# A change to a kernel

A Trainium2 kernel in raw Bass. Each change is traced through the code before it is run; then its result is given, and at the end why.

## The inputs

The reference program's inputs, by name, type and shape:

~~~text
x: float32 [1250, 512]
src: int32 [40000]
dst: int32 [40000]
edge_weight: float32 [40000]
L0_gnn_W_self: float32 [512, 512]
L0_gnn_W_neigh: float32 [512, 512]
L0_gnn_bias: float32 [512]
L0_gnn_gamma: float32 [512]
L0_gnn_beta: float32 [512]
L0_mix_Wq: float32 [512, 512]
L0_mix_bq: float32 [512]
L0_mix_Wk: float32 [512, 512]
L0_mix_bk: float32 [512]
L0_mix_Wv: float32 [512, 512]
L0_mix_bv: float32 [512]
L0_mix_Wo: float32 [512, 512]
L0_mix_bo: float32 [512]
L0_mix_W1: float32 [512, 256]
L0_mix_b1: float32 [256]
L0_mix_W2: float32 [256, 512]
L0_mix_b2: float32 [512]
L0_mix_g1: float32 [512]
L0_mix_be1: float32 [512]
L0_mix_g2: float32 [512]
L0_mix_be2: float32 [512]
L0_ffn_Wg: float32 [512, 16]
L0_ffn_bg: float32 [16]
L0_ffn_We: float32 [16, 512, 512]
L0_ffn_be: float32 [16, 512]
L1_gnn_W_conv: float32 [512, 128]
L1_gnn_b_conv: float32 [128]
L1_gnn_W_lin: float32 [128, 512]
L1_gnn_b_lin: float32 [512]
L1_mix_Wq: float32 [512, 512]
L1_mix_bq: float32 [512]
L1_mix_Wk: float32 [512, 512]
L1_mix_bk: float32 [512]
L1_mix_Wv: float32 [512, 512]
L1_mix_bv: float32 [512]
L1_mix_Wo: float32 [512, 512]
L1_mix_bo: float32 [512]
L1_mix_temperature: float32 [1]
L1_ffn_ln_g: float32 [512]
L1_ffn_ln_b: float32 [512]
L1_ffn_w_r: float32 [8, 512]
L1_ffn_b_r: float32 [8]
L1_ffn_W1: float32 [8, 512, 2048]
L1_ffn_b1: float32 [8, 2048]
L1_ffn_W2: float32 [8, 2048, 512]
L1_ffn_b2: float32 [8, 512]
~~~

## The kernel

This version passes the check below. Parts that the changes do not touch are left out, as marked.

~~~python
import math
from contextlib import ExitStack, contextmanager
import concourse.bass as bass
from concourse import mybir
ALU = mybir.AluOpType
ACT = mybir.ActivationFunctionType
F32 = mybir.dt.float32
F32R = mybir.dt.float32r
I32 = mybir.dt.int32
U32 = mybir.dt.uint32
BF16 = mybir.dt.bfloat16
AX_X = mybir.AxisListType.X
P = 128
D = 512
KD = D // P
NODES = 1250
NT = 125
T = NODES // NT
# ... lines 19 to 33 left out
DST = NB * BUCKET
# ... lines 35 to 43 left out
EXPERTS = 8
DFF = 2048
GCN = 128
SLOT_TILES = (2 * NODES + EXPERTS * (P - 1)) // P
class Steps:
    def __init__(self, engine, semaphore):
        self.engine, self.semaphore = engine, semaphore
        self.before, self.done, self.round, self.per_round = 0, 0, None, 0
# ... lines 52 to 60 left out
    def link(self, instruction):
        self.step(instruction)
        self.settle()
    @contextmanager
    def rounds(self, n, per_round):
        self.before, self.done = self.before + self.done, 0
# ... lines 67 to 70 left out
        self.before, self.done, self.round = self.before + n * per_round, 0, None
# ... lines 72 to 128 left out
class Norm:
# ... lines 130 to 143 left out
    def variance(self, nc, steps, t=None):
# ... lines 145 to 157 left out
        steps.link(v.reciprocal(rstd, std))
# ... lines 159 to 169 left out
class Positions:
    def __init__(self, nc, m, qkv, work, work2, turned, mixed_w, k_sum, q_sum, kv_t, banks):
# ... lines 172 to 177 left out
        for buffer in (work[:].rearrange("p u d -> p (u d)"), work2[:].rearrange("p u d -> p (u d)"),
                       turned[:].rearrange("p u k n -> p (u k n)")):
            pieces += [buffer[:, i * EP:(i + 1) * EP] for i in range(3)]
# ... lines 181 to 185 left out
        self.before, self.ones = m.sb("before_h", [P, P], BF16), m.sb("ones_h", [P, P], BF16)
# ... lines 187 to 195 left out
        self.ps = banks.rearrange("p (u j) n -> p u j n", u=2)
        self.ps_total = banks[0:NB, 0, 0:EP]
        self.ps_first, self.ps_table = banks[0:NB, 1, 0:1], banks[0:1, 2, 0:NG]
        names = ("padded dst_loaded loaded made filled zeroed hot_made totalled grouped offset past_made tabled base_made base_stored "
                 "base_loaded placed taken slots_made chain")
# ... lines 201 to 215 left out
    def constants(self, nc, pool, g):
        s = self.s
        nc.gpsimd.memset(self.fill, -1.0).then_inc(s["made"], 1)
        nc.gpsimd.memset(self.ones[:], 1.0).then_inc(s["made"], 1)
        nc.gpsimd.memset(g.ones[:], 1.0).then_inc(s["made"], 1)
        pool.wait_ge(s["made"], 3)
        nc.gpsimd.affine_select(out=self.before[:], in_=self.ones[:], compare_op=ALU.is_gt, fill=0.0, base=0,
                                pattern=[[1, P]], channel_multiplier=-1).then_inc(s["made"], 1)
        nc.gpsimd.affine_select(out=g.before[:], in_=g.ones[:], compare_op=ALU.is_gt, fill=0.0, base=0,
# ... lines 225 to 244 left out
    def mark(self, nc, dve, c):
        s, v, r = self.s, nc.vector, slice(0, P)
# ... lines 247 to 255 left out
    def record(self, nc, dve, c, g):
        s, v, r = self.s, nc.vector, slice(0, P)
# ... lines 258 to 271 left out
    def bases(self, nc, dve, c, g):
# ... lines 273 to 290 left out
        v.tensor_copy(g.group_offset[0:1, :], self.table).then_inc(s["taken"], 2)
# ... lines 292 to 297 left out
    def ranks(self, nc, dve, c, g):
        s, v, r = self.s, nc.vector, slice(0, P)
        for n in range(SECTIONS):
            at = slice(n * SECTION, (n + 1) * SECTION)
# ... lines 302 to 307 left out
            v.reduce_sum(rank.rearrange("p (j e) -> p j e", j=BANKS), self.chosen[r].rearrange("p j b e -> p j e b"),
                         AX_X).then_inc(s["taken"], 1)
            dve.wait_ge(s["taken"], n + 3)
# ... lines 311 to 317 left out
    def count(self, pe, g):
# ... lines 319 to 321 left out
        for e in range(EP):
            last = pe.matmul(self.ps_total[:, e:e + 1], self.hot[0:P, :, e], self.ones[0:P, 0:1], start=True, stop=True)
# ... lines 324 to 327 left out
        pe.matmul(self.ps_table, g.ones[0:NB, 0:1], self.past, start=True, stop=True).then_inc(s["tabled"], 1)
        pe.wait_ge(s["base_loaded"], 16)
        for n in range(SECTIONS):
            pe.wait_ge(s["taken"], n + 1 if n > 1 else 2)
            for j in range(BANKS):
                out = self.ps[0:P, n % 2, j, 0:NB * BANK].rearrange("p (b e) -> p b e", b=NB)
                pe.matmul(out, self.before[0:P, 0:P], self.section(self.hot[0:P], n, j), start=True, stop=False)
                last = pe.matmul(out, self.ones[0:2, 0:P], self.section(self.base_row, n, j), start=False, stop=True)
            last.then_inc(s["placed"], 1)
class Shared:
    def __init__(self, nc, stack):
        m = Memory(nc, stack)
        self.x, self.xn = None, m.sb("xn_rows", [P, T, D])
        self.ones, self.ident = m.sb("ones", [P, P]), m.sb("ident", [P, P])
        self.before, self.iota = m.sb("before", [P, P]), m.sb("iota", [P, ONE_HOT])
# ... lines 343 to 356 left out
def load_matrix(sp, buffer, matrix, arrived):
    sp.dma_start(buffer[:], matrix.rearrange("(k p) n -> p k n", p=P)).then_inc(arrived, 16)
def load_row(sp, buffer, vector, arrived):
    sp.dma_start(buffer[:], vector.partition_broadcast(P)).then_inc(arrived, 16)
# ... lines 361 to 365 left out
        part = self.arena[:, self.used:self.used + size]
# ... lines 367 to 372 left out
def flow_attention(nc, A, g, arena):
    with ExitStack() as stack:
# ... lines 375 to 385 left out
        rows = {n: m.sb(n, [P, D]) for n in ("bq", "bk", "bv", "be1")}
        rows["b2"] = b2
        after = Cut(arena[:, 2 * T * DST + T * D:])
        for n in ("bo", "g1", "g2", "be2"):
# ... lines 390 to 397 left out
        banks = m.psum("banks", [P, 8, D])
        ps_t = banks[:, 0:2, :]
        ps_a, ps_b, ps_c, ps_k, ps_q = (banks[:, i, :] for i in range(2, 7))
        ps_e = banks[:, 7, 0:HEADS]
        positions = Positions(nc, m, qkv, work, work2, turned, mixed_w, k_sum, q_sum, kv_t, banks[:])
# ... lines 403 to 410 left out
        late_turned, late_bank = k[:, 0:2, 0:KD * NT], banks[:, 7, 0:KD * NT]
# ... lines 412 to 415 left out
        def _(sp):
# ... lines 417 to 419 left out
            for n in ("g1", "be1", "bq", "bk", "bv", "g2", "be2", "bo", "b2"):
                load_row(sp, rows[n], A["L0_mix_" + n], s["weights"])
            load_row(sp, beta, A["L0_gnn_beta"], s["weights"])
# ... lines 423 to 432 left out
            load_row(sp, rows["bq"], A["L0_gnn_bias"], s["late_weights"])
# ... lines 434 to 461 left out
        def _(dve):
            v = nc.vector
            c = Steps(dve, s["chain"])
            r = slice(0, NT)
# ... lines 466 to 493 left out
            def dots(sink_to, source_to):
                with c.rounds(T // 2, 8) as j:
# ... lines 496 to 500 left out
                    for u in range(2):
                        t = j * 2 + u
                        for buf, to in ((work, sink_to), (work2, source_to)):
                            c.step(v.reduce_sum(tile(to, t), heads(buf[r, u, :]), AX_X))
# ... lines 505 to 513 left out
            c.step(v.reciprocal(sink[r], sink[r]))
            c.link(v.reciprocal(source[r], source[r]))
# ... lines 516 to 540 left out
            c.link(v.reciprocal(e_sum[r, :], ps_e[r, :]))
# ... lines 542 to 551 left out
            def attended(t, u):
                dve.wait_ge(s["d_done"], t + 3)
                c.link(v.tensor_tensor(work2[r, u, :], out(ps_b), rows["bo"][r, :], ALU.add))
# ... lines 555 to 660 left out
        def _(pe):
            for n in ("turned_out", "v_done", "scaled_used", "w_used", "d_turned", "d_done", "f_turned", "h_done", "f_done"):
                pe.sem_inc(s[n], 2)
            pe.sem_inc(s["q_out"], 1)
            pe.sem_inc(s["k_out"], 1)
            pe.sem_inc(s["v_out"], 1)
            pe.sem_inc(s["d_out"], 1)
            pe.sem_inc(s["f_out"], 1)
            pe.sem_inc(s["h_ready"], 2)
# ... lines 670 to 672 left out
            ones = g.ones[0:NT, :]
# ... lines 674 to 690 left out
            def add_sums(t, u):
                pe.wait_ge(s["q_ready"], t + 1)
                pe.matmul(ps_q, ones, tile(q, t), start=is_tile(t, 0), stop=is_tile(t, T - 1))
                pe.wait_ge(s["k_ready"], t + 1)
                last = pe.matmul(ps_k, ones, tile(k, t), start=is_tile(t, 0), stop=is_tile(t, T - 1))
# ... lines 696 to 698 left out
            def side(t):
# ... lines 700 to 709 left out
                for n, (ps, weight) in enumerate(((ps_a, w["Wq"]), (ps_b, w["Wk"]))):
# ... lines 711 to 715 left out
                    if n == 1:
                        last = pe.matmul(ps[0:NT, :], g.ones[0:1, 0:NT], rows["bq"][0:1, :], start=False, stop=True)
# ... lines 718 to 720 left out
            def add_scaled(t, u):
                pe.wait_ge(s["scaled_ready"], t * 2 + 2)
                pe.matmul(ps_q, ones, work[0:NT, u, :], start=is_tile(t, 0), stop=is_tile(t, T - 1))
                pe.matmul(ps_k, ones, work2[0:NT, u, :], start=is_tile(t, 0),
                          stop=is_tile(t, T - 1)).then_inc(s["scaled_used"], 1)
                if is_tile(t, T - 1):
                    pe.wait_ge(s["scaled_used"], T + 2)
                    pe.sem_inc(s["sums2_done"], 1)
# ... lines 729 to 732 left out
            def products(t, u):
                pe.wait_ge(s["w_ready"], t + 1)
                pe.matmul(ps_e, ones, tile(share, t), start=is_tile(t, 0), stop=is_tile(t, T - 1))
# ... lines 736 to 740 left out
                if is_tile(t, T - 1):
                    pe.wait_ge(s["w_used"], T + 2)
                    pe.sem_inc(s["kv_done"], 1)
# ... lines 744 to 755 left out
            def late_side(t, part):
# ... lines 757 to 768 left out
                if part == 1:
                    last = pe.matmul(ps[0:NT, :], g.ones[0:1, 0:NT], rows["bq"][0:1, :], start=False, stop=True)
# ... lines 771 to 808 left out
def adjacency(nc, A, g, x, arena):
# ... lines 810 to 812 left out
    with ExitStack() as stack:
# ... lines 814 to 834 left out
        def _(sp):
# ... lines 836 to 841 left out
            load_row(sp, arena[:, late:late + D], A["L0_gnn_gamma"], arrived)
# ... lines 843 to 902 left out
        def _(pe):
            pe.sem_inc(used, BUFS)
            pe.sem_inc(added, BUFS)
# ... lines 906 to 941 left out
def inverse_square_root(v, c, out, value, half_i, y, off):
    c.link(v.tensor_scalar(half_i, value.bitcast(I32), 1, None, ALU.logical_shift_right))
    c.link(v.tensor_scalar(y.bitcast(I32), half_i, -1.0, ROOT_SEED, ALU.mult, ALU.add))
    for constant in (3.0, 12.0, 768.0):
        c.link(v.tensor_tensor(off, y, value, ALU.mult))
        c.link(v.tensor_tensor(off, off, y, ALU.mult))
        c.link(v.scalar_tensor_tensor(y, off, -constant, y, ALU.add, ALU.mult))
    c.link(v.tensor_scalar(out, y, -1.0 / 8192, None, ALU.mult))
class Scalars:
    def __init__(self, m, name):
        self.stats, self.both = m.sb(name + "_stats", [P, 2, 6]), m.sb(name + "_both", [P, T, 2])
        self.value, self.y, self.off = (m.sb(f"{name}_{n}", [P, 2]) for n in ("value", "y", "off"))
        self.half_i = m.sb(name + "_half_i", [P, 2], I32)
        self.roots, self.lift = m.sb(name + "_roots", [P, T, 2]), m.sb(name + "_lift", [P, T])
    def mean(self, t):
        return self.both[0:NT, t, 0:1]
    def rstd(self, t):
        return self.roots[0:NT, t, 0:1]
    def second(self, t):
        return self.roots[0:NT, t, 1:2]
    def moments(self, v, c, x, t):
        c.link(v.bn_stats(self.stats[0:NT, t % 2, :], x))
        c.link(v.bn_aggr(self.both[0:NT, t, :], self.stats[0:NT, t % 2, :]))
    def one_root(self, v, c, t):
        value, y, off, half_i = (a[0:NT, 0:1] for a in (self.value, self.y, self.off, self.half_i))
        c.link(v.tensor_scalar(value, self.both[0:NT, t, 1:2], LN_EPS, None, ALU.add))
        c.link(v.tensor_scalar(half_i, value.bitcast(I32), 1, None, ALU.logical_shift_right))
        c.link(v.tensor_scalar(y.bitcast(I32), half_i, -1.0, ROOT_SEED, ALU.mult, ALU.add))
        for constant in (3.0, 12.0, 768.0):
            c.link(v.tensor_scalar(off, y, value, y, ALU.mult, ALU.mult))
            c.link(v.tensor_scalar(y, off, -constant, y, ALU.add, ALU.mult))
        c.link(v.tensor_scalar(self.rstd(t), y, -1.0 / 8192, None, ALU.mult))
    def take(self, v, c, x, t):
        self.moments(v, c, x, t)
        self.one_root(v, c, t)
    def take_twice(self, v, c, x, t):
        self.moments(v, c, x, t)
        c.step(v.tensor_scalar(self.value[0:NT, 0:1], self.both[0:NT, t, 1:2], LN_EPS, None, ALU.add))
        c.link(v.tensor_scalar(self.value[0:NT, 1:2], self.both[0:NT, t, 1:2], 1.0 + LN_EPS, LN_EPS * LN_EPS, ALU.mult, ALU.add))
# ... lines 981 to 987 stand in the diff
TURNS = ([("gate_w", 0)] + [("gate", t) for t in range(T)] + [("b1", 0)] + [("ln", t) for t in range(T)]
         + [("value", 0), ("value", 1), ("value", 2)]
         + [turn for t in range(T) for turn in ((("value", t + 3), ("row", t)) if t + 3 < T else (("row", t),))])
TURN = {key: n for n, key in enumerate(TURNS)}
def scatter_rows(nc, g, choices):
    for i in choices:
        n, t = divmod(i, T)
        nc.gpsimd.indirect_dma_start(
            g.slot_rows, bass.IndirectOffsetOnAxis(ap=g.slots[0:NT, n, t:t + 1], axis=0),
            g.xn[0:NT, t, :], None).then_inc(g.rows_scattered, 16)
def turned_in(nc, out, turned, x):
    for k in range(KD):
        last = nc.scalar.activation(out[:, k, :], turned[:, k, :], ACT.Identity, bias=x.ln_b[:, k:k + 1], scale=x.ln_g[:, k:k + 1])
    return last
def nodes(nc, A, g, x, arena, weights, counts, h):
    with ExitStack() as stack:
        m = Memory(nc, stack, "no_")
        def at(first, *shape):
            size = math.prod(shape)
            part = arena[:, first:first + size]
            if len(shape) == 2:
                return part.rearrange("p (a b) -> p a b", a=shape[0])
            return part
        late = 2 * T * DST + T * D
        expert, gamma = at(late, KD, D), at(late, D)
        gate_w, gate_t = at(late + 2 * D, D), at(late + 3 * D, KD, EXPERTS_0)
        early = T * DST
        wq, wk, wv, wo = (at(early + i * KD * D, KD, D) for i in range(4))
        w_conv, w_lin = at(early + 16 * D, KD, GCN), at(early + 17 * D, D)
        bq, bk, bv, b_lin, bo = (at(early + (18 + i) * D, D) for i in range(5))
        sums = m.sb("sums", [P, 2 * DST])
        in_sum = sums[:].rearrange("p (m n) -> p m n", m=2)
        conv = sums[:, 0:T * GCN].rearrange("p (t n) -> p t n", t=T)
        agg_t = sums[:, T * GCN:T * GCN + NODES]
        spans = [slice(i * KD * NT, min((i + 1) * KD * NT, NODES)) for i in range(-(-T // KD))]
        past = sums[:, 800:800 + SLOT_TILES * EXPERTS].rearrange("p (s e) -> p s e", e=EXPERTS)
        marks = sums[:, 2 * DST - T * P:].rearrange("p (t n) -> p t n", t=T)
        up_to = sums[:, 1016:1016 + EXPERTS * T].rearrange("p (e t) -> p e t", e=EXPERTS)
        same_expert = sums[:, 1096:1096 + EXPERTS * T].rearrange("p (e t) -> p e t", e=EXPERTS)
        before_less_all = sums[:, 2 * DST - T * P:2 * DST - T * P + NT]
        normed, turned = m.sb("normed", [P, 2, D]), m.sb("turned", [P, 2, KD * NT])
        qw, kw, both = m.sb("qw", [P, 2, D]), m.sb("kw", [P, 2, D]), m.sb("both", [P, D])
        scaled, turned_row, b1_rows, conv_spread = kw, qw, both[:, 0:P], both[:, P:2 * P]
        be = x.turned[:].rearrange("p k n -> p (k n)")
        in_degree, degree, positive, guess, root_y, root_off = (
            m.sb(n, [P, T]) for n in ("in_degree", "degree", "positive", "guess", "root_y", "root_off"))
        half_i = m.sb("half_i", [P, T], I32)
        gate_b, logit = x.gate_b, m.sb("logit", [EXPERTS_0, 1])
        spread = qw[0:EXPERTS_0, 0, 0:P]
        shifted, odds0 = m.sb("shifted", [P, EXPERTS_0]), m.sb("odds0", [P, EXPERTS_0])
        top0, total, best = m.sb("top0", [P, 8]), m.sb("total", [P, 1]), m.sb("best", [P, 8], U32)
        b_conv, temperature = m.sb("b_conv", [P, 1]), m.sb("temperature", [P, 1])
        small = [m.sb(f"small{i}", [P, T, HEADS]) for i in range(8)]
        qk, q_sum, k_sum, sink, alloc, comp, scale, tmp = small
        logits, equal, place, chosen, slot, _, *pick = small
        router, router_b = m.sb("router", [P, KD, EXPERTS]), m.sb("router_b", [P, EXPERTS])
        top = [m.sb("top_a", [P, T]), m.sb("top_b", [P, T])]
        least, odds = m.sb("least", [P, T]), m.sb("odds", [P, T])
        first_low, chosen_slot, gate_of = guess, (root_y, root_off), (degree, in_degree)
        in_tiles, ends, first_slot = (m.sb(n, [P, EXPERTS]) for n in ("in_tiles", "ends", "first_slot"))
        spare, last_tile = sums[:, 1200:1200 + 2 * T].rearrange("p (n t) -> p n t", n=2), total
        in_tiles_i, tile_expert = m.sb("in_tiles_i", [P, EXPERTS], I32), m.sb("tile_expert", [P, SLOT_TILES])
# ... lines 1050 to 1056 stand in the diff
                 "logits_done order_ready picked counted odds_in odds2_ready slots_ready marked first_turned "
                 "chain")
        s = {n: m.sem(n) for n in names.split()}
        r = slice(0, NT)
        block = stack.enter_context(nc.Block())
        def turn_bank(key):
            return banks[:, 4 + TURN[key] % 2, :]
        def y_bank(t):
            return banks[0:NT, (0, 7)[t % 2], :]
        @block.sync
        def _(sp):
            sp.dma_start(g.x[0:NT], g.own.rearrange("(t p) d -> p t d", p=NT)).then_inc(s["own_in"], 16)
            sp.dma_start(b1_rows, A["L1_ffn_b1"].rearrange("e (f p) -> (e f) p", p=P)).then_inc(s["tail_in"], 16)
            load_matrix(sp, router, A["L1_ffn_w_r"], s["tail_in"])
            load_row(sp, router_b, A["L1_ffn_b_r"], s["tail_in"])
# ... lines 1072 to 1083 stand in the diff
                sp.dma_start(expert[:, k, :], A["L0_ffn_We"][bass.ds(e, 1)].squeeze(0)[k * P:(k + 1) * P, :]).then_inc(s[f"expert_in{k}"], 16)
            sp.dma_start(be, A["L0_ffn_be"][bass.ds(e, 1)].squeeze(0).partition_broadcast(P)).then_inc(s["fetched"], 16)
            load_matrix(sp, wo, A["L1_mix_Wo"], s["rest_in"])
            for buffer, name in ((x.ln_g, "ln_g"), (x.ln_b, "ln_b")):
                sp.dma_start(buffer[:], A["L1_ffn_" + name].rearrange("(k p) -> p k", p=P),
                             allow_slow_non_contiguous=True).then_inc(s["rest_in"], 16)
            sp.wait_ge(s["agg_done"], len(spans))
            x.load(sp, 0, 0)
            sp.wait_ge(s["rows_made"], T)
            sp.wait_ge(s["out_done"], T)
            x.load(sp, 1, 1)
            sp.wait_ge(s["tail_in"], 16 * 5)
        @block.gpsimd
        def _(pool):
            total = in_sum[r, 0, MID:]
            for b in range(1, T):
                if b > 1:
                    pool.wait_ge(s["half_summed"], b - 1)
                nc.gpsimd.tensor_tensor(total, total if b > 1 else counts[r, 0, MID:], counts[r, b, MID:],
                                        ALU.add).then_inc(s["half_summed"], 1)
            total = in_sum[r, 1, :]
            for b in range(1, T):
                if b > 1:
                    pool.wait_ge(s["weight_summed"], b - 1)
                nc.gpsimd.tensor_tensor(total, total if b > 1 else weights[r, 0, :], weights[r, b, :],
                                        ALU.add).then_inc(s["weight_summed"], 1)
            pool.wait_ge(s["row_ready"], 1)
            for t in range(T):
                pool.wait_ge(s["ln_ready"], t + 1)
                nc.gpsimd.tensor_tensor(tile(g.x, t), tile(g.x, t), normed[r, t % 2, :], ALU.add).then_inc(s["pooled"], 1)
                pool.wait_ge(s["pooled"], 2 * t + 1)
                nc.gpsimd.tensor_tensor(tile(g.x, t), tile(g.x, t), b_lin[r], ALU.add).then_inc(s["pooled"], 1)
            pool.wait_ge(s["slots_ready"], 1)
            scatter_rows(nc, g, range(EARLY))
        @block.scalar
        def _(act):
            def evacuate(key, to, bank):
                n = TURN[key]
                act.wait_ge(s["turned_out"], n + 1)
# ... lines 1123 to 1135 left out
            act.wait_ge(s["shifted_ready"], 1)
# ... lines 1137 to 1139 left out
            for i, span in enumerate(spans):
                nc.scalar.copy(agg_t[:, span], banks[:, 1 + i, 0:span.stop - span.start]).then_inc(s["dinv_moved"], 1)
            def sigmoids(t):
                for name, buf in (("q", qw), ("k", kw)):
                    act.wait_ge(s[name + "_out"], t + 1)
                    nc.scalar.activation(buf[r, t % 2, :], buf[r, t % 2, :], ACT.Sigmoid).then_inc(s[name + "_ready"], 1)
            for t in range(T):
                if t >= 2:
                    act.wait_ge(s["conv_done"], t - 1)
                evacuate(("ln", t), turned[:, t % 2, :], turn_bank(("ln", t))[:, 0:KD * NT])
                sigmoids(t)
            act.wait_ge(s["comp_in"], 1)
            nc.scalar.activation(alloc[r], alloc[r], ACT.Sigmoid).then_inc(s["comp_ready"], 1)
            nc.scalar.activation(comp[r], comp[r], ACT.Exp).then_inc(s["comp_ready"], 1)
            def value_out(t):
                if t >= 2:
                    act.wait_ge(s["out_done"], t - 1)
                evacuate(("value", t), turned[:, t % 2, :], turn_bank(("value", t))[:, 0:KD * NT])
            def row_out(t):
                if t >= 2:
                    act.wait_ge(s["logits_done"], t - 1)
                act.wait_ge(s["turned_out"], TURN["row", t] + 1)
                turned_in(nc, turned_row[:, t % 2, 0:KD * NT].rearrange("p (k n) -> p k n", k=KD),
                          turn_bank(("row", t))[:, 0:KD * NT].rearrange("p (k n) -> p k n", k=KD), x).then_inc(s["moved_out"], 1)
            def lift(t):
                act.wait_ge(s["h_ready"], t + 1)
                nc.scalar.activation(tile(g.xn, t), tile(g.x, t), ACT.Identity, bias=column(shift, t),
                                     scale=n1.second(t)).then_inc(s["rows_made"], 1)
                nc.scalar.activation(tile(g.x, t), tile(g.x, t), ACT.Identity, bias=column(n1.lift, t),
                                     scale=column(whole, t)).then_inc(s["lifted"], 1)
            act.wait_ge(s["rest_in"], 48)
            for t in range(3):
                value_out(t)
            for t in range(T):
                lift(t)
                if t + 3 < T:
                    value_out(t + 3)
                row_out(t)
            act.wait_ge(s["odds_in"], 1)
            nc.scalar.activation(odds[r, :], odds[r, :], ACT.Exp).then_inc(s["odds2_ready"], 1)
            act.wait_ge(s["first_turned"], 1)
            turned_in(nc, x.turned, banks[:, 3, :].rearrange("p (k n) -> p k n", k=KD), x)
        @block.vector
# ... lines 1183 to 1194 stand in the diff
                dve.wait_ge(s["product_done"], t + 1)
                v.scalar_tensor_tensor(tile(g.x, t), banks[r, t % 3, :], column(in_degree, t), tile(g.x, t),
                                       ALU.mult, ALU.add).then_inc(s["taken"], 1)
                dve.wait_ge(s["taken"], t + 1)
                n1.take(v, c, tile(g.x, t), t)
                c.link(v.scalar_tensor_tensor(tile(g.x, t), tile(g.x, t), n1.mean(t), gamma[r], ALU.subtract, ALU.mult))
                c.link(v.scalar_tensor_tensor(tile(g.x, t), tile(g.x, t), n1.rstd(t), tile(h, t), ALU.mult, ALU.add))
                n1.take(v, c, tile(g.x, t), t)
                n1.lifted(v, t).then_inc(s["ec_ready"], 1)
            def inverse_root():
                dve.wait_ge(s["weight_degrees"], 1)
                c.link(v.tensor_scalar(positive[r, :], banks[r, 3, T:2 * T], 0.0, None, ALU.is_gt))
                c.link(v.tensor_tensor(degree[r, :], banks[r, 3, T:2 * T], positive[r, :], ALU.mult))
                c.link(v.tensor_tensor(degree[r, :], degree[r, :], positive[r, :], ALU.subtract))
                c.link(v.tensor_scalar(degree[r, :], degree[r, :], 1.0, None, ALU.add))
# ... lines 1210 to 1218 stand in the diff
            c.link(v.scalar_tensor_tensor(logit[:], logit[:], 1.0 / NODES, gate_b[:], ALU.mult, ALU.add))
            v.tensor_scalar(spread, g.ones[er, :], logit[:, 0:1], None, ALU.mult).then_inc(s["logits"], 1)
            dve.wait_ge(s["scored"], 1)
            scores = banks[:, 6, 0:EXPERTS_0]
# ... lines 1223 to 1242 stand in the diff
                v.tensor_tensor(both[r, :], y_bank(t), be[r, :], ALU.add).then_inc(s["y_taken"], 1)
                dve.wait_ge(s["y_taken"], t + 1)
                c.link(v.scalar_tensor_tensor(tile(g.x, t), both[r, :], top0[r, 0:1], tile(g.x, t), ALU.mult, ALU.add))
                n1.take(v, c, tile(g.x, t), t)
                if t >= 2:
                    dve.wait_ge(s["turned_out"], TURN["ln", t - 2] + 1)
                    dve.wait_ge(s["pooled"], 2 * t - 3)
                v.tensor_scalar(normed[r, t % 2, :], tile(g.x, t), n1.mean(t), n1.rstd(t), ALU.subtract,
                                ALU.mult).then_inc(s["ln_ready"], 1)
            def add_biases(t):
                for name, bank, bias, to in (("q", 1, bq, qw[r, t % 2, :]), ("k", 2, bk, kw[r, t % 2, :]),
                                             ("v", 3, bv, tile(g.xn, t))):
                    dve.wait_ge(s[name + "_done"], t + 1)
                    v.tensor_tensor(to, banks[r, bank, :], bias[r], ALU.add).then_inc(s[name + "_out"], 1)
                dve.wait_ge(s["conv_done"], t + 1)
                v.tensor_scalar(conv[r, t, :], banks[r, 6, 0:GCN], column(g.dinv, t), None, ALU.mult).then_inc(s["conv_out"], 1)
            def dots(t):
                u = t % 2
                dve.wait_ge(s["q_ready"], t + 1)
                c.step(v.reduce_sum(tile(q_sum, t), heads(qw[r, u, :]), AX_X))
                dve.wait_ge(s["k_ready"], t + 1)
                c.step(v.reduce_sum(tile(k_sum, t), heads(kw[r, u, :]), AX_X))
                c.link(v.tensor_tensor(both[r, :], qw[r, u, :], kw[r, u, :], ALU.mult))
                c.link(v.reduce_sum(tile(qk, t), heads(both[r, :]), AX_X))
            after_expert(0)
            after_expert(1)
            for t in range(T):
                add_biases(t)
                if t + 2 < T:
                    after_expert(t + 2)
                dots(t)
            dve.wait_ge(s["dinv_moved"], len(spans))
            def aggregated(i):
                dve.wait_ge(s["agg_done"], i + 1)
                span = spans[i]
                v.tensor_tensor(agg_t[:, span], agg_t[:, span], banks[:, 1 + i, 0:span.stop - span.start],
                                ALU.mult).then_inc(s["agg_out"], 1)
            eps = FLOW_EPS
# ... lines 1281 to 1283 left out
            c.link(v.reciprocal(sink[r], sink[r]))
# ... lines 1285 to 1290 left out
            c.link(v.tensor_scalar(comp[r], comp[r], temperature[r, 0:1], None, ALU.mult))
            v.tensor_tensor(comp[r], comp[r], comp[r], ALU.subtract).then_inc(s["comp_in"], 1)
            dve.wait_ge(s["comp_ready"], 2)
            c.link(v.reciprocal(tmp[r], comp[r]))
# ... lines 1295 to 1303 left out
            def out(t):
# ... lines 1305 to 1312 left out
                dve.sem_inc(s["h_ready"], 1)
            dve.wait_ge(s["rest_in"], 48)
# ... lines 1315 to 1324 left out
            v.tensor_tensor(before_less_all[r], g.before[r, r], g.ones[r, r], ALU.subtract).then_inc(s["order_ready"], 1)
# ... lines 1326 to 1329 left out
            c.link(v.tensor_tensor(logits[r], banks[r, 6, 0:T * EXPERTS].rearrange("p (t e) -> p t e", t=T),
                                   router_b[r, :].unsqueeze(1).broadcast_to(all_), ALU.add))
            numbers = g.iota[r, 0:EXPERTS].unsqueeze(1).broadcast_to(all_)
            for n in range(2):
                c.link(v.tensor_reduce(top[n][r, :], logits[r], AX_X, ALU.max))
                c.link(v.tensor_tensor(equal[r], logits[r], top[n][r, :].unsqueeze(2).broadcast_to(all_), ALU.is_equal))
                c.link(v.scalar_tensor_tensor(place[r], equal[r], -float(EXPERTS), numbers, ALU.mult, ALU.add))
                c.link(v.tensor_reduce(least[r, :], place[r], AX_X, ALU.min))
# ... lines 1338 to 1343 left out
            before_counts = banks[:, 1, 0:T * EXPERTS].rearrange("p (t e) -> p t e", t=T)
            c.link(v.tensor_tensor_scan(up_to.rearrange("p e t -> p (e t)"), same_expert.rearrange("p e t -> p (e t)"),
                                        banks[:, 2, T * EXPERTS:2 * T * EXPERTS], 0.0, ALU.mult, ALU.add))
# ... lines 1347 to 1350 left out
            c.link(v.tensor_tensor_scan(ends[:], g.ones[:, 0:EXPERTS], in_tiles[:], 0.0, ALU.mult, ALU.add))
# ... lines 1352 to 1357 left out
            for n in range(2):
                c.link(v.tensor_tensor(place[r], slot[r], pick[n][r], ALU.mult))
                c.link(v.reduce_sum(chosen_slot[n][r, :], place[r], AX_X))
# ... lines 1361 to 1366 left out
            tiles = [P, SLOT_TILES, EXPERTS]
            c.link(v.tensor_tensor(past, ends[:].unsqueeze(1).broadcast_to(tiles),
                                   g.iota[:, 0:SLOT_TILES].unsqueeze(2).broadcast_to(tiles), ALU.is_le))
            c.link(v.reduce_sum(tile_expert[:], past, AX_X))
# ... lines 1371 to 1384 left out
            c.link(v.reciprocal(own[0], own[0]))
            c.link(v.tensor_tensor(own[1], odds[r, :], own[0], ALU.mult))
            for n in range(2):
                c.step(v.tensor_tensor(chosen_slot[0][r, :], first_low[r, :], own[n], ALU.mult))
                c.link(v.scalar_tensor_tensor(chosen_slot[1][r, :], first_low[r, :], -1.0, own[1 - n], ALU.add, ALU.mult))
                c.link(v.tensor_tensor(g.gates[r, n, :], chosen_slot[0][r, :], chosen_slot[1][r, :], ALU.subtract))
        @block.tensor
        def _(pe):
            def ring(key):
                n = TURN[key]
                if n >= 2:
                    pe.wait_ge(s["moved_out"], n - 1)
                return turn_bank(key)
            def arrived(key):
                pe.wait_ge(s["moved_out"], TURN[key] + 1)
            def turn_tile(key, rows):
                bank = ring(key)
                for k in range(KD):
                    last = pe.transpose(bank[:, k * NT:(k + 1) * NT], rows[:, k * P:(k + 1) * P], g.ident[r, r])
                last.then_inc(s["turned_out"], 1)
            def degrees(n, bank, tiles, done, first=0):
                for t in tiles:
                    last = pe.matmul(banks[r, bank, first + t:first + t + 1], in_sum[r, n, t * NT:(t + 1) * NT], g.ones[r, 0:1],
                                     start=True, stop=True)
                last.then_inc(done, 1)
            def product(t):
                if t >= 3:
                    pe.wait_ge(s["taken"], t - 2)
                for b in range(T):
                    last = pe.matmul(banks[r, t % 3, :], counts[r, b, t * NT:(t + 1) * NT], g.xn[r, b, :],
                                     start=(b == 0), stop=(b == T - 1))
                last.then_inc(s["product_done"], 1)
            def gate_turn(t):
                pe.wait_ge(s["ec_normed"], t + 1)
                turn_tile(("gate", t), normed[r, t % 2, :])
            def gate(t):
                arrived(("gate", t))
                for k in range(KD):
                    last = pe.matmul(banks[0:EXPERTS_0, 7, 0:NT], gate_t[:, k, :], h[:, t, k * NT:(k + 1) * NT],
                                     start=(t == 0 and k == 0), stop=(t == T - 1 and k == KD - 1))
                if t == T - 1:
# ... lines 1426 to 1434 stand in the diff
                    bank = ring(("gate_w", 0))
                    for k in range(KD):
# ... lines 1437 to 1443 stand in the diff
                    gate_turn(t - A_LAG)
                if t > A_LAG:
                    gate(t - A_LAG - 1)
            for t in range(T - A_LAG, T):
                gate_turn(t)
                gate(t - 1)
            gate(T - 1)
            pe.wait_ge(s["logits"], 1)
            pe.matmul(banks[:, 6, 0:EXPERTS_0], spread, g.ident[0:EXPERTS_0, 0:EXPERTS_0], start=True,
# ... lines 1453 to 1460 stand in the diff
                last = pe.matmul(banks[:, 1 + t // KD, t % KD * NT:(t % KD + 1) * NT], column(g.dinv, t).broadcast_to([NT, P]),
                                 g.ident[r, r], start=True, stop=True)
            last.then_inc(s["dinv_spread"], 1)
            def through_expert(t):
                if t >= 2:
                    pe.wait_ge(s["y_taken"], t - 1)
                for k in range(KD):
                    if t == 0:
                        pe.wait_ge(s[f"expert_in{k}"], 16)
                    last = pe.matmul(y_bank(t), h[:, t, k * NT:(k + 1) * NT], expert[:, k, :], start=(k == 0), stop=(k == KD - 1))
                last.then_inc(s["y_done"], 1)
            def project(t):
                pe.wait_ge(s["ln_ready"], t + 1)
                if t == 0:
                    pe.wait_ge(s["dinv_moved"], len(spans))
                turn_tile(("ln", t), normed[r, t % 2, :])
                arrived(("ln", t))
                for name, bank, matrix in (("q", 1, wq), ("k", 2, wk), ("v", 3, wv), ("conv", 6, w_conv)):
                    if t:
# ... lines 1480 to 1485 stand in the diff
                    last.then_inc(s[name + "_done"], 1)
            through_expert(0)
            through_expert(1)
            for t in range(T):
                project(t)
                if t + 2 < T:
                    through_expert(t + 2)
            pe.wait_ge(s["q_out"], T)
            pe.wait_ge(s["k_out"], T)
            pe.wait_ge(s["v_out"], T)
            pe.wait_ge(s["conv_out"], T)
            for i, span in enumerate(spans):
                for b in range(T):
                    last = pe.matmul(banks[:, 1 + i, 0:span.stop - span.start], conv[r, b, :], weights[r, b, span],
                                     start=(b == 0), stop=(b == T - 1))
                last.then_inc(s["agg_done"], 1)
            def value_turn(t):
                pe.wait_ge(s["value_ready"], t + 1)
                turn_tile(("value", t), scaled[r, t % 2, :])
            def output(t):
                arrived(("value", t))
                pe.wait_ge(s["agg_out"], t // KD + 1)
                if t >= 2:
                    pe.wait_ge(s["out_taken"], t - 1)
                for k in range(KD):
                    pe.matmul(y_bank(t), turned[:, t % 2, k * NT:(k + 1) * NT], wo[:, k, :], start=(k == 0), stop=False)
                pe.matmul(y_bank(t), agg_t[:, t * NT:(t + 1) * NT], w_lin, start=False, stop=True).then_inc(s["out_done"], 1)
            def score(t):
                arrived(("row", t))
                for k in range(KD):
                    last = pe.matmul(banks[r, 6, t * EXPERTS:(t + 1) * EXPERTS], turned_row[:, t % 2, k * NT:(k + 1) * NT],
                                     router[:, k, :], start=(k == 0), stop=(k == KD - 1))
                last.then_inc(s["logits_done"], 1)
            pe.wait_ge(s["rest_in"], 48)
            value_turn(0)
            value_turn(1)
            output(0)
            value_turn(2)
            output(1)
# ... lines 1525 to 1539 left out
            pe.matmul(banks[:, 2, half_n:2 * half_n], g.ones[r, :], by_expert, start=True, stop=True).then_inc(s["counted"], 1)
            pe.matmul(banks[r, 1, 0:half_n], before_less_all[r], picked, start=True, stop=True).then_inc(s["counted"], 1)
            for k in range(KD):
                for t in range(T):
                    if k == 0:
                        pe.wait_ge(s["marked"], t + 1)
                    last = pe.matmul(banks[:, 3, k * P:(k + 1) * P], g.xn[r, t, k * P:(k + 1) * P], marks[r, t, :],
                                     start=(t == 0), stop=(t == T - 1))
            last.then_inc(s["first_turned"], 1)
def expert_tiles(nc, A, g, x):
    with ExitStack() as stack:
# ... lines 1551 to 1557 left out
        names = ("weights_ready rows_loaded rows_turned rows_ready up_done hidden_ready tiles_done y_out y_stored finished low_done low_scaled low_added b2_in"
                 " all_done high_scaled high_added marked marks_turned marks_ready last_done summed out_stored")
# ... lines 1560 to 1576 left out
        def _(sp):
# ... lines 1578 to 1585 left out
            for t in range(0, T, 2):
                sp.wait_ge(s["summed"], t + 1)
# ... lines 1588 to 1590 left out
        def _(pool):
            def announce(e):
                for part in ("up", "down"):
                    pool.wait_ge(x.loaded[e % 2, part], 16 * (e // 2 + 1))
                    pool.sem_inc(s["weights_ready"], 1)
# ... lines 1596 to 1603 left out
            pool.sem_inc(s["low_done"], 1)
# ... lines 1605 to 1617 left out
            pool.sem_inc(s["all_done"], 1)
# ... lines 1619 to 1628 left out
        def _(dve):
# ... lines 1630 to 1646 left out
            for t in range(T):
                dve.wait_ge(s["high_added"], t + 1)
                dve.wait_ge(s["last_done"], t + 1)
                nc.vector.tensor_tensor(g.x[0:NT, t, :], g.x[0:NT, t, :], ps_last[0:NT, t % 4, :], ALU.add).then_inc(s["summed"], 1)
            dve.wait_ge(s["summed"], T)
        @block.scalar
        def _(act):
# ... lines 1654 to 1678 left out
            for t in range(1, T, 2):
                act.wait_ge(s["summed"], t + 1)
                act.dma_start(A["out"][t * NT:(t + 1) * NT], g.x[0:NT, t, :]).then_inc(s["out_stored"], 16)
            act.wait_ge(s["y_stored"], last_end(act) * 16)
            act.sem_inc(s["finished"], 1)
            act.wait_ge(s["rows_loaded"], last_end(act) * 16 + 16)
            act.sem_inc(s["finished"], 1)
            act.wait_ge(s["finished"], 2)
        @block.tensor
        def _(pe):
            pe.sem_inc(s["hidden_ready"], 2)
            pe.sem_inc(s["tiles_done"], 1)
# ... lines 1691 to 1695 left out
            for n, amount in (("rows_loaded", 16), ("rows_turned", 1), ("rows_ready", 1)):
                pe.sem_inc(s[n], amount)
            with used_tiles(pe) as t:
                e = entry(pe, x.expert_of, t, EXPERTS - 1)
                buffer = entry(pe, x.buffer_of, t, 1)
                pe.wait_ge(s["rows_ready"], t + 1)
                pe.wait_ge(s["weights_ready"], e * 2 + 1)
                for u in range(2):
                    with pe.If(buffer == u):
# ... lines 1705 to 1714 left out
                for f in range(FC):
# ... lines 1716 to 1718 left out
                    for i in range(f * KD, (f + 1) * KD):
                        last = pe.matmul(ps_y[:], hidden_t[:, i, :],
                                         x.weights[:, bass.ds(buffer * (2 * HALF) + (HALF + i * D), D)],
# ... lines 1722 to 1730 left out
            for t in range(T):
                pe.wait_ge(s["marks_ready"], t // KD + 1)
                if t >= 4:
                    pe.wait_ge(s["summed"], t - 3)
                pe.matmul(ps_last[0:NT, t % 4, :], turned_marks[:, t * NT:(t + 1) * NT], y[:], start=True,
                          stop=True).then_inc(s["last_done"], 1)
def program(nc, A):
    with ExitStack() as stack:
        g = Shared(nc, stack)
        arena = Memory(nc, stack).sb("arena", [P, 2 * 2 * HALF])
        weights, counts = (arena[:, i * T * DST:(i + 1) * T * DST].rearrange("p (t n) -> p t n", t=T) for i in range(2))
# ... lines 1742 to 1744 left out
        with ExitStack() as layer:
# ... lines 1746 to 1748 left out
            nodes(nc, A, g, x, arena, weights, counts, rows)
# ... lines 1750 to 1756 left out
    arrays, A = {}, {}
# ... lines 1758 to 1763 left out
        A[name] = nc.dram_tensor(name, a.shape, _mybir.dt.from_np(a.dtype), kind="ExternalInput").ap()
# ... lines 1765 to 1768 left out
~~~

## The check

Each version is built for the chip and then run in the instruction-level simulator with its race detector on. The run must end, and the outputs must be finite and agree with the reference within bounds. A version can fail by a data race, a semaphore race, a deadlock, NaN or inf, wrong values, a read of memory that it has not written, or a refusal by the build. The simulator fills memory that was never written with NaN and refuses most reads of bytes that still belong to an earlier tile. The race detector takes semaphore waits and drains, with what follows from them, as order. Queue order serves between TensorE's matmuls and transposes, except in the row-tile case below; on another engine it does not order a compute instruction's write after an earlier compute instruction's read, whatever the distance. It also counts as data races, when nothing orders them, two engines on one PSUM bank and 32-partition quadrant, reads included; two matmuls from different row tiles of one tiling mode into one bank and quadrant; and two Pool instructions in which different Q7 cores both read or both write the same 16 partitions, the cores being counted from each operand's start partition. A wait on an engine's compute instruction covers its earlier compute instructions. Most reads of SBUF or PSUM bytes last written under another tensor's name are refused, padding included.

## Change 1, to the kernel above

~~~diff
--- before.py
+++ after.py
@@ -981,7 +981,8 @@
         inverse_square_root(v, c, self.roots[0:NT, t, :], self.value[0:NT, :], self.half_i[0:NT, :], self.y[0:NT, :], self.off[0:NT, :])
     def lifted(self, v, t):
         return v.tensor_scalar(column(self.lift, t), self.mean(t), -1.0, self.rstd(t), ALU.mult, ALU.mult)
-A_LAG = 4
+A_LAG = 5
+FIRST_T = 2
 EARLY = 7
 HALF_T = T // 2
 MID = HALF_T * NT
@@ -1050,7 +1051,7 @@
         n1 = Scalars(m, "n1")
         whole, shift = m.sb("whole", [P, T]), m.sb("shift", [P, T])
         banks = m.psum("banks", [P, 8, D])
-        names = ("own_in qkv_in rest_in tail_in half_summed weight_summed summed degrees weight_degrees product_done taken "
+        names = ("own_in lin_in qkv_in rest_in tail_in half_summed weight_summed summed degrees weight_degrees product_done taken "
                  "ec_ready ec_normed turned_out moved_out gate_done logits scored shifted_ready chosen fetched odds_ready gate_ready "
                  "spread_ready row_done row_ready y_done y_taken ln_ready pooled q_done k_done v_done conv_done q_out k_out v_out conv_out "
                  "q_ready k_ready dotted comp_in comp_ready expert_in0 expert_in1 expert_in2 expert_in3 roots_ready dinv_spread dinv_moved agg_done agg_out value_ready out_done out_taken h_ready lifted rows_made "
@@ -1072,12 +1073,14 @@
             load_row(sp, temperature, A["L1_mix_temperature"], s["tail_in"])
             sp.dma_start(b_conv[:], A["L1_gnn_b_conv"].rearrange("(p a) -> p a", a=1)).then_inc(s["tail_in"], 16)
             sp.wait_ge(s["product_done"], T)
+            for buffer, name in ((b_lin, "gnn_b_lin"), (bo, "mix_bo")):
+                load_row(sp, buffer, A["L1_" + name], s["lin_in"])
+            sp.dma_start(w_lin, A["L1_gnn_W_lin"]).then_inc(s["lin_in"], 16)
             for buffer, name in ((wq, "Wq"), (wk, "Wk"), (wv, "Wv")):
                 load_matrix(sp, buffer, A["L1_mix_" + name], s["qkv_in"])
             load_matrix(sp, w_conv, A["L1_gnn_W_conv"], s["qkv_in"])
-            for buffer, name in ((bq, "mix_bq"), (bk, "mix_bk"), (bv, "mix_bv"), (b_lin, "gnn_b_lin"), (bo, "mix_bo")):
+            for buffer, name in ((bq, "mix_bq"), (bk, "mix_bk"), (bv, "mix_bv")):
                 load_row(sp, buffer, A["L1_" + name], s["qkv_in"])
-            sp.dma_start(w_lin, A["L1_gnn_W_lin"]).then_inc(s["qkv_in"], 16)
             sp.wait_ge(s["chosen"], 1)
             e = sp.value_load(best[0:1, 0:1], min_val=0, max_val=EXPERTS_0 - 1)
             for k in range(KD):
@@ -1183,12 +1186,13 @@
         def _(dve):
             v = nc.vector
             c = Steps(dve, s["chain"])
-            v.reduce_sum(in_sum[r, 0, 0:MID], counts[r, :, 0:MID].rearrange("p b n -> p n b"), AX_X).then_inc(s["summed"], 1)
+            for n in (slice(0, FIRST_T * NT), slice(FIRST_T * NT, MID)):
+                v.reduce_sum(in_sum[r, 0, n], counts[r, :, n].rearrange("p b n -> p n b"), AX_X).then_inc(s["summed"], 1)
             def degrees_in(i):
-                part = in_degree[r, i * HALF_T:(i + 1) * HALF_T]
+                tiles = slice((0, FIRST_T, HALF_T)[i], (FIRST_T, HALF_T, T)[i])
                 dve.wait_ge(s["degrees"], i + 1)
-                c.link(v.tensor_scalar(part, banks[r, (6, 3)[i], i * HALF_T:(i + 1) * HALF_T], 1.0, None, ALU.max))
-                c.link(v.reciprocal(part, part))
+                c.link(v.tensor_scalar(in_degree[r, tiles], banks[r, (6, 7, 3)[i], tiles], 1.0, None, ALU.max))
+                c.link(v.reciprocal(in_degree[r, tiles], in_degree[r, tiles]))
             degrees_in(0)
             dve.wait_ge(s["own_in"], 16)
             def combine(t):
@@ -1210,9 +1214,16 @@
                 inverse_square_root(v, c, guess[r, :], degree[r, :], half_i[r, :], root_y[r, :], root_off[r, :])
                 c.link(v.tensor_tensor(g.dinv[r, :], guess[r, :], positive[r, :], ALU.mult))
             for t in range(T):
+                if t == FIRST_T:
+                    degrees_in(1)
                 if t == HALF_T:
-                    degrees_in(1)
+                    degrees_in(2)
                 combine(t)
+            inverse_root()
+            dve.sem_inc(s["roots_ready"], 1)
+            dve.wait_ge(s["tail_in"], 16 * 5)
+            c.link(v.reciprocal(temperature[:], temperature[:]))
+            v.tensor_scalar(conv_spread, g.ones[:], b_conv[:, 0:1], None, ALU.mult).then_inc(s["spread_ready"], 1)
             er = slice(0, EXPERTS_0)
             dve.wait_ge(s["gate_done"], 1)
             c.link(v.reduce_sum(logit[:], banks[er, 7, 0:NT], AX_X))
@@ -1223,20 +1234,16 @@
             c.link(v.max(top0[:], scores))
             v.max_index(best[:], top0[:], scores).then_inc(s["chosen"], 1)
             v.tensor_scalar(shifted[:], scores, top0[:, 0:1], None, ALU.subtract).then_inc(s["shifted_ready"], 1)
-            inverse_root()
-            dve.sem_inc(s["roots_ready"], 1)
+            dve.wait_ge(s["lin_in"], 16 * 3)
+            c.link(v.tensor_tensor(b_lin, b_lin, bo, ALU.add))
             dve.wait_ge(s["odds_ready"], 1)
             c.link(v.reciprocal(total[:], total[:]))
             c.link(v.max(top0[:], odds0[:]))
             c.link(v.tensor_scalar(top0[:], top0[:], total[:, 0:1], None, ALU.mult))
-            dve.wait_ge(s["tail_in"], 16 * 5)
-            c.link(v.reciprocal(temperature[:], temperature[:]))
-            dve.wait_ge(s["qkv_in"], 16 * 10)
-            v.tensor_scalar(conv_spread, g.ones[:], b_conv[:, 0:1], None, ALU.mult).then_inc(s["spread_ready"], 1)
-            c.link(v.tensor_tensor(b_lin, b_lin, bo, ALU.add))
             dve.wait_ge(s["row_done"], 1)
             v.tensor_tensor(b_lin, b_lin, banks[:, 6, :], ALU.add).then_inc(s["row_ready"], 1)
             dve.wait_ge(s["row_ready"], 1)
+            dve.wait_ge(s["qkv_in"], 16 * 7)
             dve.wait_ge(s["fetched"], 16)
             def after_expert(t):
                 dve.wait_ge(s["y_done"], t + 1)
@@ -1426,9 +1433,12 @@
                     last.then_inc(s["gate_done"], 1)
             for t in range(T):
                 product(t)
+                if t == 0:
+                    pe.wait_ge(s["summed"], 1)
+                    degrees(0, 6, range(FIRST_T), s["degrees"])
                 if t == 1:
-                    pe.wait_ge(s["summed"], 1)
-                    degrees(0, 6, range(HALF_T), s["degrees"])
+                    pe.wait_ge(s["summed"], 2)
+                    degrees(0, 7, range(FIRST_T, HALF_T), s["degrees"])
                 if t == 2:
                     pe.wait_ge(s["half_summed"], T - 1)
                     degrees(0, 3, range(HALF_T, T), s["degrees"])
@@ -1437,7 +1447,7 @@
                         last = pe.transpose(bank[:, k * EXPERTS_0:(k + 1) * EXPERTS_0], gate_w[0:EXPERTS_0, k * P:(k + 1) * P],
                                             g.ident[0:EXPERTS_0, 0:EXPERTS_0])
                     last.then_inc(s["turned_out"], 1)
-                if t == 8:
+                if t == T - 1:
                     pe.wait_ge(s["weight_summed"], T - 1)
                     degrees(1, 3, range(T), s["weight_degrees"], T)
                 if t >= A_LAG:
@@ -1453,8 +1463,9 @@
                       stop=True).then_inc(s["scored"], 1)
             pe.wait_ge(s["tail_in"], 16 * 5)
             pe.transpose(ring(("b1", 0))[:, 0:P], b1_rows, g.ident[:]).then_inc(s["turned_out"], 1)
-            pe.wait_ge(s["qkv_in"], 16 * 10)
+            pe.wait_ge(s["lin_in"], 16 * 3)
             pe.wait_ge(s["spread_ready"], 1)
+            pe.wait_ge(s["shifted_ready"], 1)
             pe.matmul(banks[:, 6, :], conv_spread, w_lin, start=True, stop=True).then_inc(s["row_done"], 1)
             pe.wait_ge(s["roots_ready"], 1)
             for t in range(T):
@@ -1480,6 +1491,8 @@
                         pe.wait_ge(s[name + "_out"], t)
                     elif name == "conv":
                         pe.wait_ge(s["row_ready"], 1)
+                    if not t and name == "q":
+                        pe.wait_ge(s["qkv_in"], 16 * 7)
                     for k in range(KD):
                         last = pe.matmul(banks[r, bank, 0:GCN] if name == "conv" else banks[r, bank, :],
                                          turned[:, t % 2, k * NT:(k + 1) * NT], matrix[:, k, :], start=(k == 0), stop=(k == KD - 1))
~~~

### Trace

1. Hunks in order.
- Constants: `A_LAG` 4 to 5, new `FIRST_T = 2`.
- Names: new semaphore `lin_in`.
- Sync: `b_lin`, `bo`, `w_lin` load first, onto `lin_in`. `wq`, `wk`, `wv`, `w_conv`, `bq`, `bk`, `bv` stay on `qkv_in`.
- Vector start: one reduction of `counts` becomes two. `degrees_in` has three parts on banks 6, 7, 3.
- Vector loop end: `inverse_root`, `roots_ready`, the `tail_in` wait, the temperature reciprocal and `conv_spread` move before the gate sum.
- Vector after scores: `lin_in` wait and `b_lin + bo`; the `qkv_in` wait becomes 112 and moves after `row_ready`.
- Tensor loop: degrees at t=0 (bank 6), t=1 (bank 7), t=2 (bank 3); weight degrees at t=9 instead of 8.
- Tensor row: waits on `lin_in` 48 and `shifted_ready` 1.
- Tensor `project`: waits on `qkv_in` 112 at t=0, name "q".

2. Ranges of the split. NT=125, T=10, HALF_T=5, MID=625. The reductions write `in_sum[r, 0, 0:250]` and `250:625`. Tensor tiles 0 and 1 read 0:250 after `summed` 1; tiles 2, 3, 4 read 250:625 after `summed` 2. Pool writes 625 onward, which is disjoint. Both increments come from Vector in order, and a wait on the second covers the first. Ranges and counts agree.

3. Columns. `degrees` writes column `first + t` with first=0: bank 6 columns 0:2, bank 7 columns 2:5, bank 3 columns 5:10. `degrees_in(i)` reads banks (6, 7, 3) at slices 0:2, 2:5, 5:10. `combine(0)` and `combine(1)` use `in_degree` 0 and 1, part 1 runs before `combine(2)`, and part 2 before `combine(5)`. Every column is made before its use.

4. Can the start of the loop deadlock? Tensor: product(0), wait `summed` 1, degrees 1; product(1), wait `summed` 2, degrees 2; product(2), wait `half_summed` 9, degrees 3. Vector issues both reductions before its first wait on `degrees`. Pool's `half_summed` chain waits on nothing of Vector or Tensor. product(3) waits for `taken` 1, which needs only degrees 1, product 0 and the `own_in` load. No cycle.

5. Bank 7 is the new sharing. Is there a conflict between Vector's read in `degrees_in(1)` and `gate(0)`? With A_LAG=5, `gate(t - A_LAG - 1)` first runs at t=6. product(6) has waited for `taken` 4, signalled by `combine(3)`, which follows `degrees_in(1)` on Vector. A wait on Vector's later instruction covers the read. `gate(0)` starts with `start=True` at k=0, so by the Trainium skill's PSUM page the written bits of the bank and quadrant are cleared; the stale degree values are overwritten and cannot be added. Closed.

6. Bank 3 at t=9. Weight degrees write columns 10:20. product(9) waits for `taken` 7, from `combine(6)`, after `degrees_in(2)` read bank 3. `inverse_root` waits for `weight_degrees` before reading. The next writes are the `dinv` spread, behind `roots_ready`, incremented after the last `c.link`. Banks 1 and 2 were read in the combines, earlier still on Vector. Ordered.

7. Lag 5. In the loop, t=5 to 9 turn gates 0 to 4, and t=6 to 9 score gates 0 to 3. The tail `range(5, 10)` turns 5 to 9 and scores 4 to 8; `gate(9)` ends. Ring order stays turn(n+1), gate(n), as in `TURNS`. Does product(9) wait on a gate? It waits on `taken` 7, and `combine` as printed waits on `product_done` and its own chain, not on ScalarE. The middle of the scalar loop is left out, but its order against the turns is not altered. No printed cycle.

8. Does Vector's early wait for `weight_degrees` stall Tensor? After product(9), Tensor waits only for Pool's `weight_summed` 9, which Pool makes without waiting on Vector. Then Vector proceeds and Tensor can run the gate tail. `tail_in` counts five transfers (b1_rows, router, router_b, temperature, b_conv), all issued before Sync waits on `product_done`. No deadlock.

9. Overwriting `counts`. `early = T * DST` is the region of `counts`. The `lin_in` loads wait on `product_done` 10. The Vector reductions are covered since Tensor waited `summed` 2 at t=1, and Pool's reads by `half_summed` 9 at t=2. Had Tensor waited only for `summed` 1, the second reduction would be loose; it does not.

10. Transfer counts. `lin_in`: two rows plus `w_lin` give 48, and both waiters ask 48. `qkv_in`: three matrices, `w_conv` and three rows give 112, and both waiters ask 112. The DMA page says only the full count means landed; both waits are for the full total. Whether an omitted line still waits for 160 is not visible.

11. Bank 6. `spread_ready` formerly came after Vector read `scores`; now it comes before. Can the row matmul overwrite bank 6 under `max`, `max_index` or the subtraction? Tensor now also has `pe.wait_ge(s["shifted_ready"], 1)`. That increment is on the last reader of `scores`, and covers the two earlier ones. The earlier `scored` matmul waits on `logits`, far after `degrees_in(0)`. Closed. Does that wait deadlock? The subtraction needs only `scored`, signalled before it on Tensor.

12. `both`. `conv_spread` is `both[:, 128:256]`, while `b1_rows` holds 0:128, so the early write is disjoint. Tensor reads it after `spread_ready`; `after_expert` writes `both` after `row_done`, which also follows the b1 transpose. Whether an omitted scalar line touches `both` earlier is not shown.

13. `top0`: the subtraction reads it, and `v.max(top0[:], odds0[:])` later rewrites it. The links of `inverse_root` no longer lie between. The new `c.link` on `b_lin` waits on a later Vector instruction and covers the read; ScalarE's own `shifted_ready` wait before `odds_ready` gives a second path. The same link orders `b_lin` before the row addition.

14. First uses. The q, k, v and conv matmuls come after Tensor's `qkv_in` wait at "q"; `add_biases` comes after Vector's wait. `w_lin` in `output` is covered by Tensor's `lin_in` wait. Pool reads `b_lin` after `row_ready`. `g.dinv` is read by Tensor after `roots_ready` and by Vector later in its own queue past the link.

15. Weighing: no printed line gives a fault. The riskiest new access is the row matmul into bank 6 after `spread_ready` moved ahead of the score reads, closed by the added `shifted_ready` wait; next is the bank 7 degree read, closed by `taken` 4 before `gate(0)`. The remaining risk lies in omitted lines that might use `summed`, `qkv_in` or `both`. The forecast is a pass.

Verdict before the run: it passes the check (chance of passing: 88 in 100).

### Result

The version passed the check. It also gave the right result on a Trainium2 chip.

## Why change 1 passed

A near version failed with a data race:

~~~text
PsumBankConflict: PSUM bank conflict (core 0): PE WRITE(no_banks) and the earlier DVE READ(no_banks) both use PSUM bank 6, partitions 0-31, and nothing orders them: the earlier instruction is DVE instruction #1259 and engine PE is only synchronized with DVE instructions through #1258.
Prior Instruction I-8027 : DVE TensorScalarPtr wait:S[no_degrees]>=1 out=[dt.float32@no_in_degree_set:[[10, 125], [1, 2]]] in=[dt.float32@no_banks_set+3072:[[4096, 125], [1, 2]], 1] op0=AluOpType.max reverse0=False op1=AluOpType.bypass reverse1=False apply_transpose=False is_tensor_scalar_addr=False is_scalar_tensor_tensor=False is_tensor_tensor_scan=False negate_second_output=False  update:S[no_chain]++1
[cut]
~~~

From that version to this one:

~~~diff
--- before.py
+++ after.py
@@ -1192,5 +1192,5 @@
                 tiles = slice((0, FIRST_T, HALF_T)[i], (FIRST_T, HALF_T, T)[i])
                 dve.wait_ge(s["degrees"], i + 1)
-                c.link(v.tensor_scalar(in_degree[r, tiles], banks[r, (6, 6, 3)[i], tiles], 1.0, None, ALU.max))
+                c.link(v.tensor_scalar(in_degree[r, tiles], banks[r, (6, 7, 3)[i], tiles], 1.0, None, ALU.max))
                 c.link(v.reciprocal(in_degree[r, tiles], in_degree[r, tiles]))
             degrees_in(0)
@@ -1439,5 +1439,5 @@
                 if t == 1:
                     pe.wait_ge(s["summed"], 2)
-                    degrees(0, 6, range(FIRST_T, HALF_T), s["degrees"])
+                    degrees(0, 7, range(FIRST_T, HALF_T), s["degrees"])
                 if t == 2:
                     pe.wait_ge(s["half_summed"], T - 1)
~~~

The easiest place to break is the second degree group. At t=1 Tensor waits only for `pe.wait_ge(s["summed"], 2)`. That wait covers the two Vector reductions, but not the read in `degrees_in(0)` that follows them.

The passing version writes this group with `degrees(0, 7, range(FIRST_T, HALF_T), s["degrees"])`. Bank 6 therefore stays untouched while Vector may be reading it.

The near version wrote to bank 6. Its message names Vector #1259, the `max` over two columns of bank 6, and says Tensor is synchronized only through #1258, likely the second reduction. The columns differ, 0:2 against 2:5. The deciding rule, in the check's text and the Trainium skill's PSUM page, goes by bank and 32-partition quadrant, reads included. That page measured such collisions on trn2 as real errors.

Bank 7 is safe later too. `gate(0)` first runs at t=6, after `product(6)` waited for `taken` 4. `combine(3)` gives that count, after `degrees_in(1)` has read the bank.

The kernel before the change had one degree group in bank 6, so no second group was written there beside that early read; the next printed write to bank 6, the `scored` matmul, waits for `logits`. The row matmul into bank 6 is held behind the score reads by `pe.wait_ge(s["shifted_ready"], 1)`. Removing that wait was not run.

The trace in hindsight. The forecast was right. Step 5 closes the later reuse of bank 7, through `taken` 4 before `gate(0)`, and step 11 the row matmul into bank 6. No step set the t=1 degree write against the read in `degrees_in(0)`, the pair on which the near version failed; step 3 only lists the banks and compares columns.

Step 9 is false in its aside "Had Tensor waited only for `summed` 1, the second reduction would be loose". `product(9)` waits for `taken` 7, given by `combine(6)`, and both reductions precede that on Vector. `product_done` 10 would cover them anyway.

Steps 7, 10, 12 and 13 touched left-out lines: the scalar evacuations, a possible wait for 160, other uses of `both`, and the body of `Steps` or the `odds_ready` producer. The pass settles these doubts for the simulator, and the chip run gave the right result.

To carry over. When one PSUM result is split into several groups, check each later group's write against the other engine's read of the earlier group by bank and quadrant, not by column, and find the wait that covers that read or a separate bank.
